# A change to a kernel

A Trainium2 kernel in Tile for eight cores. Each change is traced through the code before it is run; then its result is given, and at the end why.

## The kernel

This version passes the check below.

~~~python
import concourse.bass as bass
from concourse import mybir
F32 = mybir.dt.float32
BF = mybir.dt.bfloat16
FH = mybir.dt.float16
U32 = mybir.dt.uint32
I32 = mybir.dt.int32
ALU = mybir.AluOpType
AF = mybir.ActivationFunctionType
AX = mybir.AxisListType
C8 = ("core_a", "core_b", "hbm")
GROUPS = [list(range(8))]
BIG = 1.0e16
CAP = 384
NCH = CAP // 128
WIN = 208
LOS = (0, 48)
FORCE_DENSE = False
def input_shard_spec():
    return {"x": (C8, None), "adj": (C8, None)}
class K:
    pass
def kernel(tc, ins, outs):
    nc = tc.nc
    with (
        tc.sbuf_pool(name="cst", bufs=1) as cst,
        tc.sbuf_pool(name="wk", bufs=2) as wk,
        tc.sbuf_pool(name="wk4", bufs=4) as wk4,
        tc.tile_pool(name="ps", bufs=8, space=bass.MemoryType.PSUM) as psp,
        tc.tile_pool(name="dr", bufs=1, space=bass.MemoryType.DRAM) as dr,
    ):
        body(tc, nc, ins, outs[0], cst, wk, wk4, psp, dr)
def body(tc, nc, ins, out, cst, wk, wk4, psp, dr):
    v, s, t, g, sp = nc.vector, nc.scalar, nc.tensor, nc.gpsimd, nc.sync
    def psf():
        return psp.tile([128, 512], F32, name="psf", tag="ps")
    def psb():
        return psp.tile([128, 1024], BF, name="psb", tag="ps")
    def mm(o, l, r, first, last):
        t.matmul(o, l, r, start=first, stop=last)
    def T(name, shape, dt=BF, tag=None):
        return cst.tile(shape, dt, name=name, tag=tag or name)
    def cp(eng, o, i):
        if eng is s:
            s.copy(o, i)
        else:
            eng.tensor_copy(o, i)
    ET_ = mybir.EngineType
    plan = []
    def at(when, fn):
        plan.append((when, len(plan), fn))
    def run_plan():
        todo = sorted(plan, key=lambda e: (e[0], e[1]))
        plan.clear()
        with tc.manual_schedule(engines={ET_.PE, ET_.Activation, ET_.DVE}):
            for _, _, fn in todo:
                fn()
    s.preload_act_table_set("natural_log_exp_and_others")
    x0 = T("x0", [128, 2, 256])
    sp.dma_start(out=x0[:], in_=ins["x"][:, :].rearrange("(a p) c -> p a c", p=128))
    adj = T("adj", [128, 2, 2048])
    for a in range(2):
        for hf in range(2):
            sp.dma_start(
                out=adj[:, a, hf * 1024 : hf * 1024 + 1024],
                in_=ins["adj"][a * 128 : a * 128 + 128, hf * 1024 : hf * 1024 + 1024],
            )
    def load(name, shape, src, dt=BF, eng=sp):
        w = T(name, shape, dt)
        eng.dma_start(out=w[:], in_=src)
        return w
    nw = load("nw", [128, 2], ins["L0_gnn_node_w"][:, :].rearrange("(c p) o -> p (c o)", p=128))
    E = load("E", [128, 2, 256], ins["L0_gnn_edge_w"][:, :].rearrange("(c p) e -> p c e", p=128))
    fc1 = T("fc1", [128, 4, 2, 256])
    for e in range(0, 4, 2):
        sp.dma_start(out=fc1[:, e : e + 2, :, :], in_=ins["L0_ffn_fc1_w"][e : e + 2, :, :].rearrange("e (c p) i -> p e c i", p=128))
    g0b = load("g0b", [1, 256], ins["L0_gnn_bias"][:].unsqueeze(0))
    gt5 = T("gt5", [5, 256])
    sp.dma_start(out=gt5[0:4, :], in_=ins["L0_ffn_gate_w"][:, :])
    sp.dma_start(out=gt5[4:5, :], in_=ins["L0_ffn_thr_w"][:, :])
    W0 = load("W0", [128, 2, 256], ins["L0_gnn_weight"][:, :].rearrange("(c p) e -> p c e", p=128))
    fc2 = T("fc2", [128, 4, 2, 256])
    for e in range(0, 4, 2):
        sp.dma_start(out=fc2[:, e : e + 2, :, :], in_=ins["L0_ffn_fc2_w"][e : e + 2, :, :].rearrange("e (c p) o -> p e c o", p=128))
    lA = T("lA", [128, 2, 4, 32])
    lB = T("lB", [128, 256])
    v.memset(lA[:], 0.0)
    v.memset(lB[:], 0.0)
    for c in range(2):
        sp.dma_start(
            out=lA[:, c, :, 0:16],
            in_=ins["L0_ffn_lora_A"][:, c * 128 : c * 128 + 128, :].rearrange("e p r -> p e r"),
        )
    for e in range(4):
        sp.dma_start(out=lB[e * 32 : e * 32 + 16, :], in_=ins["L0_ffn_lora_B"][e, :, :])
    mx8 = load("mx8", [8, 256], ins["L1_ffn_mixer_w"][:, :])
    mxb = load("mxb", [1, 8], ins["L1_ffn_mixer_b"][:].unsqueeze(0))
    eb = load("eb", [8, 256], ins["L1_ffn_expert_biases"][:, :])
    Wk = T("Wk", [128, 2, 8, 64])
    Wv = T("Wv", [128, 2, 8, 64])
    Wq = T("Wq", [128, 2, 8, 64])
    Wo = T("Wo", [128, 4, 256])
    ew = T("ew", [128, 8, 2, 256])
    def l1_loads():
        v.memset(Wk[0:1, 0, 0, 0:1], 0.0)
        for w_, nm in ((Wk, "L1_gnn_Wks"), (Wv, "L1_gnn_Wvs")):
            for c in range(2):
                sp.dma_start(out=w_[:, c, :, :], in_=ins[nm][:, c * 128 : c * 128 + 128, :].rearrange("h p k -> p h k"))
        sp.dma_start(out=Wo[:], in_=ins["L1_gnn_Wo"][:, :, :].rearrange("(u w) k o -> (w k) u o", w=2))
        for c in range(2):
            sp.dma_start(out=Wq[:, c, :, :], in_=ins["L1_gnn_Wqs"][:, c * 128 : c * 128 + 128, :].rearrange("h p k -> p h k"))
        for k in range(0, 8, 2):
            sp.dma_start(out=ew[:, k : k + 2, :, :], in_=ins["L1_ffn_expert_weights"][k : k + 2, :, :].rearrange("e (c p) i -> p e c i", p=128))
    at(29.3, l1_loads)
    onesf = T("onesf", [128, 128], F32)
    onesb = T("onesb", [1, 128])
    epsc = T("epsc", [128, 1], F32)
    code = T("code", [128, 2048], FH)
    v.memset(onesf[:], 1.0)
    v.memset(epsc[:], 1e-5)
    v.memset(onesb[:], 1.0)
    identf = T("identf", [128, 128], F32)
    ident = T("ident", [128, 128])
    for q in range(4):
        g.iota(code[:, q * 512 : q * 512 + 512], pattern=[[1, 512]], base=1 + q * 512, channel_multiplier=0, allow_small_or_imprecise_dtypes=True)
        if q == 0:
            g.affine_select(identf[:], onesf[:], pattern=[[1, 128]], compare_op=ALU.is_equal, fill=0.0, base=0, channel_multiplier=-1)
    tri = T("tri", [128, 128], FH)
    nones = T("nones", [128, 32], F32)
    gc = T("gc", [128, 4], F32)
    halfm = T("halfm", [128, 2], FH)
    skc = T("skc", [128, NCH, 16], F32)
    ob64 = T("ob64", [128, 128], FH)
    dup = T("dup", [128, 4, 4, 32], FH)
    Pz = [[T(f"Pz{w}{i}", [128, 256]) for i in range(3)] for w in range(2)]
    v.memset(tri[:], 0.0)
    v.memset(nones[:], -1.0)
    v.memset(halfm[:], 0.0)
    v.memset(halfm[0:64, 0:1], 1.0)
    v.memset(halfm[64:128, 1:2], 1.0)
    for j in range(4):
        b = slice(j * 32, j * 32 + 32)
        for i, val in enumerate(((0.0, 0.0, WIN + 0.5, -1.0e6), (384.0, 128.0, 1.0e6, LOS[1] - 0.5))[j % 2]):
            v.memset(gc[b, i : i + 1], val)
    v.memset(ob64[:], 0.0)
    for j in range(2):
        v.memset(ob64[j * 64 : j * 64 + 64, j * 64 : j * 64 + 64], 1.0)
    for w in range(2):
        for i in range(3):
            if w == 0:
                v.memset(Pz[w][i][:, WIN:256], 0.0)
            else:
                v.memset(Pz[w][i][:, 0 : LOS[1]], 0.0)
    def consts1():
        for j in range(4):
            b = slice(j * 32, j * 32 + 32)
            g.affine_select(
                tri[b, b], (nones if j % 2 else onesf)[b, 0:32], pattern=[[1, 32]],
                compare_op=ALU.is_ge if j % 2 else ALU.is_gt, fill=0.0, base=0, channel_multiplier=-1,
            )
        g.iota(skc[:], pattern=[[-128, NCH], [1, 16]], base=0, channel_multiplier=-1, allow_small_or_imprecise_dtypes=True)
    ln = {}
    def ln_stats(key, xt, aa):
        for a in aa:
            st = T(f"st{key}{a}", [128, 6], F32)
            v.bn_stats(out=st[:], in_=xt[:, a, :])
            ln[key, a] = st
    def ln_stats2(key, aa):
        for a in aa:
            mv = T(f"mv{key}{a}", [128, 2], F32)
            v.bn_aggr(out=mv[:], in_=ln[key, a][:])
            rs = T(f"rs{key}{a}", [128, 1], F32)
            s.activation(rs[:], mv[:, 1:2], AF.Ln, bias=epsc[:])
            s.activation(rs[:], rs[:], AF.Exp, scale=-0.5)
            ln[key, a] = (mv, rs)
    def ln_apply(key, xt, xn, aa):
        for a in aa:
            mv, rs = ln[key, a]
            v.tensor_scalar(
                out=xn[:, a, :], in0=xt[:, a, :], scalar1=mv[:, 0:1], scalar2=rs[:],
                op0=ALU.subtract, op1=ALU.mult,
            )
    def rowsT(xn, xT, aa, eng):
        p = psb()
        n = len(aa) * 128
        for c in range(2):
            for i, a in enumerate(aa):
                o = c * n + i * 128
                t.transpose(p[:, o : o + 128], xn[:, a, c * 128 : c * 128 + 128], ident[:])
        cp(eng, xT[:, :, aa[0] * 128 : aa[0] * 128 + n], p[:, 0 : 2 * n].rearrange("p (c r) -> p c r", c=2))
    def wpiece(w_flat, srcs, b, eng, scale=None):
        p = psb()
        for i, sr in enumerate(srcs):
            t.transpose(p[:, i * 128 : i * 128 + 128], sr, ident[:])
        o = w_flat[:, b * 128 : (b + len(srcs)) * 128]
        if scale is not None and eng is s:
            s.mul(o, p[:, 0 : len(srcs) * 128], scale)
        elif scale is not None:
            v.tensor_scalar(out=o, in0=p[:, 0 : len(srcs) * 128], scalar1=scale, scalar2=None, op0=ALU.mult)
        else:
            cp(eng, o, p[:, 0 : len(srcs) * 128])
    def wt_at(when, step, name, srcs, outshape, engs=(s,), scale=None):
        w = T(name, outshape)
        axes = " ".join(f"x{i}" for i in range(len(outshape) - 1))
        flat = w[:].rearrange(f"p {axes} -> p ({axes})")
        for n, b in enumerate(range(0, len(srcs), 4)):
            at(when + n * step, lambda b=b, n=n: wpiece(flat, srcs[b : b + 4], b, engs[n % len(engs)], scale))
        return w
    xn0 = T("xn0", [128, 2, 256])
    xnT0 = T("xnT0", [128, 2, 256])
    lg = T("lg", [128, 2], F32)
    def ident_():
        v.tensor_copy(ident[:], identf[:])
    at(9.5, ident_)
    at(11.0, lambda: ln_stats(0, x0, (0, 1)))
    at(11.5, lambda: ln_stats2(0, (0, 1)))
    at(12.7, lambda: ln_apply(0, x0, xn0, (0, 1)))
    at(14.2, lambda: rowsT(xn0, xnT0, (0, 1), s))
    def logits():
        plg = psf()
        for a in range(2):
            for c in range(2):
                mm(plg[:, a : a + 1], xnT0[:, c, a * 128 : a * 128 + 128], nw[:, c : c + 1], c == 0, c == 1)
        s.copy(lg[:], plg[:, 0:2])
    at(15.0, logits)
    ag0 = dr.tile([2048, 256], BF, name="ag0")
    lgall = T("lgall", [128, 8, 2], F32)
    cand = T("cand", [128, 2, 32], FH)
    cand2 = T("cand2", [128, 2, 32], FH)
    J = T("J", [128, 2, 17], FH)
    rowsum = T("rowsum", [128, 2], F32)
    junk = T("junk", [128, 2048])
    deg = T("deg", [128, 2], F32)
    degh = T("degh", [128, 2], FH)
    off = T("off", [128, 2], F32)
    off1 = T("off1", [128, 2], F32)
    end = T("end", [128, 2], F32)
    vals = T("vals", [128, 2, 4, 512], FH, tag="UT1")
    R = T("R", [128, 2, CAP], FH)
    slot1 = code[:, 0:CAP]
    idx = [T(f"idx{a}", [128, NCH, 2], U32) for a in range(2)]
    def seg_mul(a, q, eng):
        sl = slice(q * 512, q * 512 + 512)
        eng.tensor_tensor(out=vals[:, a, q, :], in0=adj[:, a, sl], in1=code[:, sl], op=ALU.mult)
    def seg_max(a, q):
        v.max(out=cand[:, a, q * 8 : q * 8 + 8], in_=vals[:, a, q, :])
    def top16(a):
        v.max(out=J[:, a, 0:8], in_=cand[:, a, :])
        v.match_replace(out=cand2[:, a, :], in_to_replace=J[:, a, 0:8], in_values=cand[:, a, :], imm_value=0.0)
        v.max(out=J[:, a, 8:16], in_=cand2[:, a, :])
        has = wk.tile([128, 16], F32, name="has")
        v.tensor_scalar(out=has[:], in0=J[:, a, 0:16], scalar1=0.5, scalar2=0.0, op0=ALU.is_gt, op1=ALU.add, accum_out=deg[:, a : a + 1])
        v.tensor_copy(degh[:, a : a + 1], deg[:, a : a + 1])
    Jp = [T(f"Jp{a}", [128, 2, 17], FH) for a in range(2)]
    def slots(a):
        poff = psf()
        mm(poff[:, 0:1], tri[:], degh[:, a : a + 1], True, True)
        v.tensor_scalar(out=off[:, a : a + 1], in0=poff[:, 0:1], scalar1=gc[:, 0:1], scalar2=None, op0=ALU.add)
        v.tensor_scalar(out=off1[:, a : a + 1], in0=off[:, a : a + 1], scalar1=1.0, scalar2=None, op0=ALU.add)
        v.tensor_add(end[:, a : a + 1], off[:, a : a + 1], deg[:, a : a + 1])
        v.tensor_copy(J[:, a, 16:17], off[:, a : a + 1])
        cl = wk.tile([128, CAP], FH, name="cl")
        v.tensor_scalar(out=cl[:], in0=slot1, scalar1=off1[:, a : a + 1], scalar2=end[:, a : a + 1], op0=ALU.max, op1=ALU.min)
        v.tensor_tensor(
            out=Jp[a][:], in0=J[:, a, :].unsqueeze(1).to_broadcast([128, 2, 17]),
            in1=halfm[:].unsqueeze(2).to_broadcast([128, 2, 17]), op=ALU.mult,
        )
        v.tensor_tensor(out=R[:, a, :], in0=cl[:], in1=slot1, op=ALU.is_equal)
    psl = {}
    def select(a):
        psel = psf()
        psl[a] = psel
        for c in range(NCH):
            mm(psel[:, c * 34 : c * 34 + 34], R[:, a, c * 128 : c * 128 + 128], Jp[a][:].rearrange("p h k -> p (h k)"), True, True)
    def indices(a):
        pv = psl[a][:, 0 : NCH * 34].rearrange("p (c h k) -> p c h k", c=NCH, h=2)
        oh = wk.tile([128, NCH, 2, 16], F32, name="oh")
        for c in range(1):
            v.tensor_tensor(
                out=oh[:], in0=skc[:].unsqueeze(2).to_broadcast([128, NCH, 2, 16]),
                in1=pv[:, :, :, 16:17].to_broadcast([128, NCH, 2, 16]), op=ALU.add,
            )
        v.scalar_tensor_tensor(out=oh[:], in0=oh[:], scalar=0.0, in1=pv[:, :, :, 0:16], op0=ALU.is_equal, op1=ALU.mult)
        codes = wk.tile([128, NCH, 2], F32, name="codes")
        v.tensor_reduce(out=codes[:], in_=oh[:], axis=AX.X, op=ALU.add)
        v.tensor_scalar(out=codes[:], in0=codes[:], scalar1=-1.0, scalar2=0.0, op0=ALU.add, op1=ALU.max)
        v.tensor_scalar(out=idx[a][:], in0=codes[:], scalar1=2047.0, scalar2=None, op0=ALU.min)
    for q in range(4):
        at(12.0 + q, lambda q=q: seg_mul(0, q, g if q == 3 else v))
        at(12.1 + q, lambda q=q: seg_max(0, q))
    at(15.05, lambda: seg_mul(1, 0, g))
    at(15.06, consts1)
    for q in range(1, 4):
        at(15.07 + q * 0.01, lambda q=q: seg_mul(1, q, g))
    at(16.0, lambda: top16(0))
    at(16.8, lambda: seg_max(1, 0))
    at(17.0, lambda: slots(0))
    at(18.5, lambda: select(0))
    at(18.6, lambda: seg_max(1, 1))
    at(18.7, lambda: indices(0))
    at(20.5, lambda: seg_max(1, 2))
    at(20.6, lambda: seg_max(1, 3))
    at(20.7, lambda: top16(1))
    at(22.0, lambda: slots(1))
    at(23.0, lambda: select(1))
    at(23.4, lambda: indices(1))
    for a in range(2):
        at(12.75 + 2.1 * a, lambda a=a: s.activation(junk[:], adj[:, a, :], AF.Copy, accum_out=rowsum[:, a : a + 1]))
    M0 = T("M0", [128, 2, 256])
    qt0 = T("qt0", [128, 2, 256])
    x0b = T("x0b", [128, 2, 256], F32)
    ET = wt_at(16.0, 1, "ET", [E[:, dc, c * 128 : c * 128 + 128] for c in range(2) for dc in range(2)], [128, 2, 256])
    def m0_():
        pm = psf()
        for dc in range(2):
            for c in range(2):
                mm(pm[:, dc * 256 : dc * 256 + 256], ET[:, c, dc * 128 : dc * 128 + 128], ET[:, c, :], c == 0, c == 1)
        s.mul(M0[:].rearrange("p c e -> p (c e)"), pm[:], -1.0)
    def qt0_():
        pq = psf()
        for ec in range(2):
            for dc in range(2):
                mm(pq[:, ec * 256 : ec * 256 + 256], M0[:, dc, ec * 128 : ec * 128 + 128], xnT0[:, dc, :], dc == 0, dc == 1)
        s.copy(qt0[:].rearrange("p c r -> p (c r)"), pq[:])
    def x0b_():
        pb = psf()
        mm(pb[:, 0:256], onesb[:], g0b[:], True, True)
        for a in range(2):
            v.tensor_tensor(out=x0b[:, a, :], in0=x0[:, a, :], in1=pb[:, 0:256], op=ALU.add)
    at(17.5, m0_)
    at(18.0, qt0_)
    at(29.1, x0b_)
    nd = {}
    na = T("na", [128, 2], F32)
    def node1():
        m1 = wk.tile([128, 1], F32, name="m1")
        v.reduce_max(out=m1[:], in_=lgall[:].rearrange("p r a -> p (r a)"), axis=AX.X)
        pt = psf()
        t.transpose(pt[0:1, 0:128], m1[:], identf[:])
        nd["pt"] = pt
    def node2():
        m2 = wk.tile([1, 1], F32, name="m2")
        v.tensor_reduce(out=m2[:], in_=nd["pt"][0:1, 0:128], axis=AX.X, op=ALU.max, negate=True)
        pt2 = psf()
        mm(pt2[:, 0:1], onesf[0:1, :], m2[:], True, True)
        nd["pt2"] = pt2
    def node3():
        nmax = wk.tile([128, 1], F32, name="nmax")
        v.tensor_copy(nmax[:], nd["pt2"][:, 0:1])
        ex = wk.tile([128, 16], F32, name="ex")
        es = wk.tile([128, 1], F32, name="es")
        s.activation(ex[:], lgall[:].rearrange("p r a -> p (r a)"), AF.Exp, bias=nmax[:], accum_out=es[:])
        s.activation(na[:], lg[:], AF.Exp, bias=nmax[:])
        pt3 = psf()
        mm(pt3[:, 0:1], onesf[:], es[:], True, True)
        nd["pt3"] = pt3
    def node4():
        rt = wk.tile([128, 1], F32, name="rt")
        v.reciprocal(rt[:], nd["pt3"][:, 0:1])
        v.tensor_scalar(out=na[:], in0=na[:], scalar1=rt[:], scalar2=None, op0=ALU.mult)
    at(27.35, node1)
    at(27.55, node2)
    at(27.9, node3)
    at(28.6, node4)
    selfc = T("selfc", [128, 2], F32)
    selfn = T("selfn", [128, 2], F32)
    spos = T("spos", [128, 2], F32)
    flag = T("flag", [128, 1], I32)
    nf = T("nf", [128, 1], F32)
    offw = T("offw", [128, 2, 3], F32)
    offwh = T("offwh", [128, 2, 3], FH)
    ck = {}
    def selfcode():
        pv = nc.vector.partition_id()
        for a in range(2):
            sj = wk.tile([128, 128], F32, name="sj")
            v.tensor_tensor_reduce(
                out=sj[:], in0=identf[:], in1=code[:, bass.ds(pv * 256 + a * 128, 128)], scale=1.0, scalar=0.0,
                op0=ALU.mult, op1=ALU.add, accum_out=selfc[:, a : a + 1],
            )
    def windows():
        v.tensor_scalar(out=offw[:, :, 0], in0=off[:], scalar1=gc[:, 1:2], scalar2=1.0, op0=ALU.subtract, op1=ALU.add)
        v.tensor_scalar(out=offw[:, :, 1], in0=end[:], scalar1=gc[:, 1:2], scalar2=None, op0=ALU.subtract)
    def rowinfo():
        for a in range(2):
            has = wk.tile([128, 16], F32, name="has2")
            v.tensor_scalar(out=has[:], in0=J[:, a, 0:16], scalar1=selfc[:, a : a + 1], scalar2=0.0, op0=ALU.is_equal, op1=ALU.add, accum_out=selfn[:, a : a + 1])
            has = wk.tile([128, 16], F32, name="has3")
            v.tensor_scalar(out=has[:], in0=J[:, a, 0:16], scalar1=selfc[:, a : a + 1], scalar2=0.0, op0=ALU.is_gt, op1=ALU.add, accum_out=spos[:, a : a + 1])
        v.tensor_add(offw[:, :, 2], offw[:, :, 0], spos[:])
        v.tensor_copy(offwh[:], offw[:])
        ptot = psf()
        mm(ptot[:, 0:2], ob64[:], degh[:], True, True)
        pd = psf()
        for j in range(4):
            mm(pd[:, j * 6 : j * 6 + 6], dup[:, j, :, :].rearrange("p w m -> p (w m)"), offwh[:].rearrange("p a k -> p (a k)"), True, True)
        ck["tot"], ck["pd"] = ptot, pd
    def complete():
        bad = wk.tile([128, 10], F32, name="bad")
        v.tensor_tensor(out=bad[:, 0:2], in0=rowsum[:], in1=deg[:], op=ALU.not_equal)
        v.tensor_scalar(out=bad[:, 2:4], in0=selfn[:], scalar1=1.0, scalar2=None, op0=ALU.not_equal)
        v.tensor_scalar(out=bad[:, 4:6], in0=offw[:, :, 1], scalar1=gc[:, 2:3], scalar2=None, op0=ALU.is_gt)
        v.tensor_scalar(out=bad[:, 6:8], in0=offw[:, :, 0], scalar1=1.0, scalar2=gc[:, 3:4], op0=ALU.subtract, op1=ALU.is_lt)
        v.tensor_scalar(out=bad[:, 8:10], in0=ck["tot"][:, 0:2], scalar1=CAP + 0.5, scalar2=None, op0=ALU.is_gt)
        nbad = wk.tile([128, 1], F32, name="nbad")
        v.tensor_reduce(out=nbad[:], in_=bad[:], axis=AX.X, op=ALU.add)
        pbad = psf()
        mm(pbad[:, 0:1], onesf[:], nbad[:], True, True)
        ck["bad"] = pbad
    def flags():
        v.tensor_scalar(out=flag[:], in0=ck["bad"][:, 0:1], scalar1=0.0, scalar2=None, op0=ALU.is_gt)
        if FORCE_DENSE:
            v.memset(flag[:], 1)
        v.tensor_scalar(out=nf[:], in0=flag[:], scalar1=-1.0, scalar2=1.0, op0=ALU.mult, op1=ALU.add)
    maskA = T("maskA", [128, 2, 256])
    maskD = [[T(f"maskD{ti}{w}", [128, WIN]) for w in range(2)] for ti in range(4)]
    dsc = T("dsc", [128, 4, 2, 3], F32)
    def mask0(a):
        cl = wk.tile([128, 256], FH, name="cl0")
        v.tensor_scalar(out=cl[:], in0=code[:, 0:256], scalar1=offw[:, a, 0:1], scalar2=offw[:, a, 1:2], op0=ALU.max, op1=ALU.min)
        ne = wk.tile([128, 256], FH, name="ne0")
        v.tensor_tensor(out=ne[:], in0=cl[:], in1=code[:, 0:256], op=ALU.not_equal)
        v.tensor_scalar(out=maskA[:, a, :], in0=ne[:], scalar1=BIG, scalar2=None, op0=ALU.mult)
    def mask1(ti, w):
        a, j = ti // 2, (ti % 2) * 2 + w
        sl = code[:, LOS[w] : LOS[w] + WIN]
        md = maskD[ti][w]
        cl = wk.tile([128, WIN], FH, name="cl1")
        g.tensor_scalar(out=cl[:], in0=sl, scalar1=dsc[:, j, a, 0:1], scalar2=dsc[:, j, a, 1:2], op0=ALU.max, op1=ALU.min)
        dd = wk.tile([128, WIN], FH, name="dd1")
        g.tensor_tensor(out=dd[:], in0=cl[:], in1=sl, op=ALU.subtract)
        g.tensor_tensor(out=dd[:], in0=dd[:], in1=dd[:], op=ALU.mult)
        eq = wk.tile([128, WIN], BF, name="eq1")
        g.tensor_scalar(out=eq[:], in0=dd[:], scalar1=0.5, scalar2=BIG, op0=ALU.is_gt, op1=ALU.mult)
        sb = wk.tile([128, WIN], BF, name="sb1")
        g.tensor_scalar(out=sb[:], in0=sl, scalar1=dsc[:, j, a, 2:3], scalar2=-0.01, op0=ALU.is_equal, op1=ALU.mult)
        g.tensor_tensor(out=md[:], in0=eq[:], in1=sb[:], op=ALU.add)
    at(22.9, selfcode)
    at(27.4, windows)
    at(27.6, lambda: mask0(0))
    at(28.0, rowinfo)
    at(28.4, complete)
    at(28.9, flags)
    at(29.2, lambda: v.tensor_copy(dsc[:].rearrange("p j a k -> p (j a k)"), ck["pd"][:, 0:24]))
    at(30.4, lambda: mask0(1))
    at(21.9, lambda: v.tensor_copy(dup[:], identf[:].rearrange("p (j m) -> p j m", j=4).unsqueeze(2).to_broadcast([128, 4, 4, 32])))
    gwT = T("gwT", [128, 2, 8])
    mwT = T("mwT", [128, 2, 8])
    BFm = T("BFm", [128, 256])
    def gates():
        p = psb()
        for c in range(2):
            t.transpose(p[:, c * 8 : c * 8 + 5], gt5[:, c * 128 : c * 128 + 128], ident[0:5, 0:5])
        s.copy(gwT[:, :, 0:5], p[:, 0:16].rearrange("p (c k) -> p c k", c=2)[:, :, 0:5])
    def mixers():
        p = psb()
        for c in range(2):
            t.transpose(p[:, c * 8 : c * 8 + 8], mx8[:, c * 128 : c * 128 + 128], ident[0:8, 0:8])
        s.copy(mwT[:].rearrange("p c k -> p (c k)"), p[:, 0:16])
    def bfm():
        pbf = psf()
        for e in range(4):
            for oc in range(2):
                mm(pbf[e * 32 : e * 32 + 32, 0:256], BT[:, oc, e * 32 : e * 32 + 32], fc2T[:, oc, e, :], oc == 0, oc == 1)
        s.copy(BFm[:], pbf[:, 0:256])
    at(19.9, gates)
    at(44.9, mixers)
    fc1T = wt_at(18.7, 0.75, "fc1T", [fc1[:, e, hc, ic * 128 : ic * 128 + 128] for e in range(4) for ic in range(2) for hc in range(2)], [128, 4, 2, 256])
    fc2T = wt_at(23.5, 0.8, "fc2T", [fc2[:, e, dc, oc * 128 : oc * 128 + 128] for oc in range(2) for e in range(4) for dc in range(2)], [128, 2, 4, 256])
    BT = wt_at(27.45, 1, "BT", [lB[:, oc * 128 : oc * 128 + 128] for oc in range(2)], [128, 2, 128])
    at(34.0, bfm)
    WkT = wt_at(38.6, 3.2, "WkT", [Wk[:, dc, 2 * u : 2 * u + 2, :].rearrange("p h k -> p (h k)") for u in range(4) for dc in range(2)], [128, 4, 256], scale=-0.125)
    WvT = wt_at(40.2, 3.2, "WvT", [Wv[:, dc, 2 * u : 2 * u + 2, :].rearrange("p h k -> p (h k)") for u in range(4) for dc in range(2)], [128, 4, 256])
    Wvo = T("Wvo", [128, 2, 8, 256])
    def wvo(h, eng):
        u, rows = h // 2, slice((h % 2) * 64, (h % 2) * 64 + 64)
        p = psf()
        for dc in range(2):
            mm(p[:, dc * 256 : dc * 256 + 256], WvT[rows, u, dc * 128 : dc * 128 + 128], Wo[rows, u, :], True, True)
        cp(eng, Wvo[:, :, h, :], p[:].rearrange("p (c o) -> p c o", c=2))
    def exchange0():
        with tc.collective(replica_groups=GROUPS, shared_outs=[ag0[:], lgall[:]], sems=2) as cc:
            r0, r1 = cc.sems
            i0 = cc.remote_dma_broadcast_einops(
                ag0[:].rearrange("(r a p) c -> r a p c", r=8, p=128), xn0[:], remote_sem=r0, repeat="R p a c -> S R a p c"
            )
            i1 = cc.remote_dma_broadcast_einops(lgall[:], lg[:], remote_sem=r1, repeat="R p a -> S p R a")
            cc.wait_inc(r0, i0, acquire=[ag0[:]])
            cc.wait_inc(r1, i1, acquire=[lgall[:]])
    def gather(name, src, a, hf, gs):
        gt = T(f"{name}{a}{hf}", [128, NCH, 256], tag=f"gat{a * 2 + hf}")
        for c in range(NCH):
            g.indirect_dma_start(
                out=gt[:, c, :], out_offset=None, in_=src,
                in_offset=bass.IndirectOffsetOnAxis(ap=idx[a][:, c, hf : hf + 1], axis=0),
            )
        gs[a * 2 + hf] = gt
    g0 = {}
    at(15.2, exchange0)
    at(20.4, lambda: [gather("ga", ag0[:], 0, hf, g0) for hf in range(2)])
    at(24.8, lambda: [gather("ga", ag0[:], 1, hf, g0) for hf in range(2)])
    run_plan()
    rv = nc.values_load(flag[0:1, 0:1], min_val=0, max_val=1)
    def dense(lvl, src, qt):
        nh = 1 if lvl == 0 else 8
        with tc.sbuf_pool(name=f"dn{lvl}", bufs=1) as dn:
            xr = dn.tile([128, 16, 256], BF, name="xr")
            sp.dma_start(out=xr[:], in_=src[:].rearrange("(j p) c -> p j c", p=128))
            xT = dn.tile([128, 2, 2048], BF, name="xT")
            for j in range(0, 16, 4):
                p = psb()
                for c in range(2):
                    for jj in range(4):
                        o = c * 512 + jj * 128
                        t.transpose(p[:, o : o + 128], xr[:, j + jj, c * 128 : c * 128 + 128], ident[:])
                for c in range(2):
                    v.tensor_copy(xT[:, c, j * 128 : j * 128 + 512], p[:, c * 512 : c * 512 + 512])
            mk = dn.tile([128, 2048], BF, name="mk")
            sm = dn.tile([128, 2048], F32, name="dsm")
            P = dn.tile([128, 2048], BF, name="dP")
            mn4 = dn.tile([128, 4], F32, name="mn4")
            mn = dn.tile([128, 1], F32, name="dmn")
            rsum = dn.tile([128, 1], F32, name="drs")
            for a in range(2):
                if lvl == 0:
                    v.tensor_scalar(out=mk[:], in0=adj[:, a, :], scalar1=0.0, scalar2=BIG, op0=ALU.is_le, op1=ALU.mult)
                else:
                    ey = dn.tile([128, 2048], BF, name="ey", tag="ep")
                    v.tensor_scalar(out=ey[:], in0=code[:], scalar1=selfc[:, a : a + 1], scalar2=None, op0=ALU.is_equal)
                    v.tensor_tensor(out=mk[:], in0=adj[:, a, :], in1=ey[:], op=ALU.max)
                    v.tensor_scalar(out=mk[:], in0=mk[:], scalar1=-BIG, scalar2=BIG, op0=ALU.mult, op1=ALU.add)
                    v.tensor_scalar(out=ey[:], in0=ey[:], scalar1=-0.01, scalar2=None, op0=ALU.mult)
                    v.tensor_tensor(out=mk[:], in0=mk[:], in1=ey[:], op=ALU.add)
                UTd = dn.tile([128, nh, 2, 128], BF, name="UTd")
                for h in range(nh):
                    lq = dn.tile([128, 2, 128], BF, name="lq")
                    for ec in range(2):
                        i = qt(a, h, ec)
                        o = lq[:, ec, :]
                        if lvl:
                            o = o.rearrange("p (w r) -> p w r", w=4)
                        v.tensor_copy(o, i)
                    for b in range(4):
                        ps = psf()
                        for ec in range(2):
                            mm(ps[:], lq[:, ec, :], xT[:, ec, b * 512 : b * 512 + 512], ec == 0, ec == 1)
                        v.tensor_tensor_reduce(
                            out=sm[:, b * 512 : b * 512 + 512], in0=ps[:], in1=mk[:, b * 512 : b * 512 + 512], scale=1.0, scalar=3.0e38,
                            op0=ALU.add, op1=ALU.min, accum_out=mn4[:, b : b + 1],
                        )
                    v.tensor_reduce(out=mn[:], in_=mn4[:], axis=AX.X, op=ALU.min)
                    s.activation(P[:], sm[:], AF.Exp, bias=mn[:], scale=-1.0, accum_out=rsum[:])
                    v.reciprocal(rsum[:], rsum[:])
                    v.tensor_scalar(out=P[:], in0=P[:], scalar1=rsum[:], scalar2=None, op0=ALU.mult)
                    if lvl == 0:
                        v.tensor_tensor(out=P[:], in0=P[:], in1=adj[:, a, :], op=ALU.mult)
                    PT = dn.tile([128, 16, 128], BF, name="dPT", tag="ep")
                    for j in range(0, 16, 8):
                        p = psb()
                        for jj in range(8):
                            t.transpose(p[:, jj * 128 : jj * 128 + 128], P[:, (j + jj) * 128 : (j + jj) * 128 + 128], ident[:])
                        s.copy(PT[:, j : j + 8, :].rearrange("p j r -> p (j r)"), p[:])
                    pu = psf()
                    for dc in range(2):
                        for j in range(16):
                            mm(pu[:, dc * 128 : dc * 128 + 128], xr[:, j, dc * 128 : dc * 128 + 128], PT[:, j, :], j == 0, j == 15)
                    v.tensor_copy(UTd[:, h, :, :], pu[:, 0:256].rearrange("p (c r) -> p c r", c=2))
                po = psf()
                for h in range(nh):
                    for dc in range(2):
                        mm(po[:, 0:256], UTd[:, h, dc, :], W0[:, dc, :] if lvl == 0 else Wvo[:, dc, h, :], h == 0 and dc == 0, h == nh - 1 and dc == 1)
                if lvl == 0:
                    v.scalar_tensor_tensor(out=x0b[:, a, :], in0=po[:, 0:256], scalar=na[:, a : a + 1], in1=x0b[:, a, :], op0=ALU.mult, op1=ALU.add)
                else:
                    v.tensor_tensor(out=x2[:, a, :], in0=x2[:, a, :], in1=po[:, 0:256], op=ALU.add)
    with tc.If(rv > 0):
        dense(0, ag0, lambda a, h, ec: qt0[:, ec, a * 128 : a * 128 + 128])
    x1 = T("x1", [128, 2, 256], F32)
    x2 = T("x2", [128, 2, 256], F32)
    xts = {}
    st = {}
    def make_xt(key, gs, ti, eng):
        p = psb()
        for c in range(NCH):
            for ec in range(2):
                o = ec * CAP + c * 128
                t.transpose(p[:, o : o + 128], gs[ti][:, c, ec * 128 : ec * 128 + 128], ident[:])
        xt = wk4.tile([128, 2, CAP], BF, name="xt")
        cp(eng, xt[:].rearrange("p c r -> p (c r)"), p[:, 0 : 2 * CAP])
        xts[key, ti] = xt
    def soft_min(key, ps, mask, n):
        sm = wk4.tile([128, 256], F32, name="sm")
        mn = wk4.tile([128, 1], F32, name="mn")
        v.tensor_tensor_reduce(out=sm[:, 0:n], in0=ps, in1=mask, scale=1.0, scalar=3.0e38, op0=ALU.add, op1=ALU.min, accum_out=mn[:])
        pe = wk4.tile([128, 256], BF, name="pe")
        rsum = wk4.tile([128, 1], F32, name="rsum")
        s.activation(pe[:, 0:n], sm[:, 0:n], AF.Exp, bias=mn[:], scale=-1.0, accum_out=rsum[:])
        st[key] = (pe, rsum)
    def soft_norm(key, out, n):
        pe, rsum = st.pop(key)
        ri = wk4.tile([128, 1], F32, name="ri")
        v.reciprocal(ri[:], rsum[:])
        v.tensor_scalar(out=out, in0=pe[:, 0:n], scalar1=ri[:], scalar2=nf[:], op0=ALU.mult, op1=ALU.mult)
    def a0_scores(a):
        ps = psf()
        for j in range(4):
            for ec in range(2):
                r = a * 128 + j * 32
                w = j % 2
                mm(ps[j * 32 : j * 32 + 32, 0:256], qt0[:, ec, r : r + 32], xts[0, a * 2 + j // 2][:, ec, w * 128 : w * 128 + 256], ec == 0, ec == 1)
        soft_min((0, a), ps[:, 0:256], maskA[:, a, :], 256)
    def a0_norm(a):
        P = wk.tile([128, 256], BF, name="P0")
        soft_norm((0, a), P[:], 256)
        st["P0", a] = P
    def a0_T(a):
        P = st.pop(("P0", a))
        p = psb()
        for c in range(2):
            t.transpose(p[:, c * 128 : c * 128 + 128], P[:, c * 128 : c * 128 + 128], ident[:])
        PT = wk.tile([128, 2, 128], BF, name="PT0")
        v.tensor_copy(PT[:].rearrange("p c r -> p (c r)"), p[:, 0:256])
        st["PT0", a] = PT
    def a0_U(a):
        PT = st.pop(("PT0", a))
        pu = psf()
        for j in range(4):
            w = j % 2
            for dc in range(2):
                o = dc * 128 + j * 32
                for c in range(2):
                    mm(pu[:, o : o + 32], g0[a * 2 + j // 2][:, w + c, dc * 128 : dc * 128 + 128], PT[:, c, j * 32 : j * 32 + 32], c == 0, c == 1)
        UT = wk.tile([128, 2, 128], BF, name="UT0")
        s.copy(UT[:].rearrange("p c r -> p (c r)"), pu[:, 0:256])
        po = psf()
        for dc in range(2):
            mm(po[:, 0:256], UT[:, dc, :], W0[:, dc, :], dc == 0, dc == 1)
        v.scalar_tensor_tensor(out=x1[:, a, :], in0=po[:, 0:256], scalar=na[:, a : a + 1], in1=x0b[:, a, :], op0=ALU.mult, op1=ALU.add)
    xn1 = T("xn1", [128, 2, 256])
    xnT1 = T("xnT1", [128, 2, 256])
    hT = T("hT", [128, 4, 2, 256], tag="fc2")
    wg = T("wg", [128, 2, 4], F32)
    def gating1(a):
        pg = psf()
        st["pg", a] = pg
        for c in range(2):
            mm(pg[:, 0:5], xnT1[:, c, a * 128 : a * 128 + 128], gwT[:, c, 0:5], c == 0, c == 1)
    def gating2(a):
        pg = st.pop(("pg", a))
        gm = wk.tile([128, 1], F32, name="gm")
        v.tensor_reduce(out=gm[:], in_=pg[:, 0:4], axis=AX.X, op=ALU.max)
        t5 = wk.tile([128, 5], F32, name="t5")
        v.tensor_scalar(out=t5[:, 4:5], in0=pg[:, 4:5], scalar1=-1.0, scalar2=None, op0=ALU.mult)
        v.tensor_scalar(out=t5[:, 0:4], in0=pg[:, 0:4], scalar1=gm[:], scalar2=None, op0=ALU.subtract)
        s.activation(t5[:], t5[:], AF.Exp)
        st["t5", a] = t5
    def gating3(a):
        t5 = st.pop(("t5", a))
        den = wk.tile([128, 2], F32, name="den")
        v.tensor_reduce(out=den[:, 0:1], in_=t5[:, 0:4], axis=AX.X, op=ALU.add)
        v.tensor_scalar(out=den[:, 1:2], in0=t5[:, 4:5], scalar1=4.0, scalar2=4.0, op0=ALU.mult, op1=ALU.add)
        v.reciprocal(den[:], den[:])
        wgt = wk.tile([128, 4], F32, name="wgt")
        v.tensor_scalar(out=wgt[:], in0=t5[:, 0:4], scalar1=den[:, 0:1], scalar2=den[:, 1:2], op0=ALU.mult, op1=ALU.subtract)
        ws = wk.tile([128, 1], F32, name="ws")
        v.tensor_scalar(out=wgt[:], in0=wgt[:], scalar1=0.0, scalar2=0.0, op0=ALU.max, op1=ALU.add, accum_out=ws[:])
        v.scalar_tensor_tensor(out=ws[:], in0=ws[:], scalar=0.0, in1=ws[:], op0=ALU.is_equal, op1=ALU.add)
        v.reciprocal(ws[:], ws[:])
        v.tensor_scalar(out=wg[:, a, :], in0=wgt[:], scalar1=ws[:], scalar2=None, op0=ALU.mult)
    def hidden(a, e2):
        ph = psf()
        for e in range(2):
            for hc in range(2):
                o = (e * 2 + hc) * 128
                for ic in range(2):
                    mm(ph[:, o : o + 128], fc1T[:, e2 * 2 + e, ic, hc * 128 : hc * 128 + 128], xnT1[:, ic, a * 128 : a * 128 + 128], ic == 0, ic == 1)
        o = hT[:, e2 * 2 : e2 * 2 + 2, :, a * 128 : a * 128 + 128].rearrange("p e c r -> p (e c) r")
        i = ph[:].rearrange("p (u r) -> p u r", u=4)
        if e2 == 0:
            s.activation(o, i, AF.Relu)
        else:
            v.tensor_relu(o, i)
    def lora(a):
        plo = psf()
        for e in range(4):
            for hc in range(2):
                mm(plo[:, e * 32 : e * 32 + 32], hT[:, e, hc, a * 128 : a * 128 + 128], lA[:, hc, e, :], hc == 0, hc == 1)
        low = wk.tile([128, 4, 32], BF, name="low")
        v.tensor_tensor(
            out=low[:], in0=plo[:, 0:128].rearrange("p (e r) -> p e r", r=32),
            in1=wg[:, a, :].unsqueeze(2).to_broadcast([128, 4, 32]), op=ALU.mult,
        )
        p = psb()
        t.transpose(p[:, 0:128], low[:].rearrange("p e r -> p (e r)"), ident[:])
        loT = wk.tile([128, 128], BF, name="loT")
        s.copy(loT[:], p[:, 0:128])
        pf = psf()
        mm(pf[:, 0:256], loT[:], BFm[:], True, True)
        v.tensor_tensor(out=x2[:, a, :], in0=x1[:, a, :], in1=pf[:, 0:256], op=ALU.add)
    xn2 = T("xn2", [128, 2, 256])
    xnT2 = T("xnT2", [128, 2, 256])
    for a in range(2):
        b = 29.6 + 5.8 * a
        at(b - 2.6, lambda a=a: make_xt(0, g0, a * 2, s))
        at(b + 0.3, lambda a=a: make_xt(0, g0, a * 2 + 1, s))
        at(b + 1.3, lambda a=a: a0_scores(a))
        at(b + 3.0, lambda a=a: a0_norm(a))
        at(b + 3.6, lambda a=a: a0_T(a))
        at(b + 4.3, lambda a=a: a0_U(a))
        at(b + 6.5, lambda a=a: ln_stats(1, x1, (a,)))
        at(b + 6.7, lambda a=a: ln_stats2(1, (a,)))
        at(b + 7.9, lambda a=a: ln_apply(1, x1, xn1, (a,)))
        at(b + 8.3, lambda a=a: rowsT(xn1, xnT1, (a,), s))
        at(b + 9.2, lambda a=a: gating1(a))
        at(b + 9.3, lambda a=a: hidden(a, 0))
        at(b + 9.5, lambda a=a: gating2(a))
        at(b + 9.8, lambda a=a: hidden(a, 1))
        at(b + 10.2, lambda a=a: gating3(a))
        at(b + 11.2, lambda a=a: lora(a))
        at(b + 13.5, lambda a=a: ln_stats(2, x2, (a,)))
        at(b + 13.7, lambda a=a: ln_stats2(2, (a,)))
        at(b + 14.9, lambda a=a: ln_apply(2, x2, xn2, (a,)))
        at(b + 15.3, lambda a=a: rowsT(xn2, xnT2, (a,), s))
    for h in range(8):
        at(45.5 + 1.0 * h, lambda h=h: wvo(h, s if h % 2 else v))
    for ti in range(4):
        for w in range(2):
            at(31.0, lambda ti=ti, w=w: mask1(ti, w))
    ag1 = dr.tile([2048, 256], BF, name="ag1")
    def exchange1():
        with tc.collective(replica_groups=GROUPS, shared_outs=[ag1[:]], sems=2) as cc:
            agv = ag1[:].rearrange("(r a p) c -> r a p c", r=8, p=128)
            incs = []
            for a in range(2):
                incs.append(cc.remote_dma_broadcast_einops(agv[:, a, :, :], xn2[:, a, :], remote_sem=cc.sems[a], repeat="R p c -> S R p c"))
            for a in range(2):
                cc.wait_inc(cc.sems[a], incs[a], acquire=[ag1[:]])
    qT = T("qT", [128, 4, 256])
    qt1 = T("qt1", [128, 2, 8, 8, 32])
    g1 = {}
    def q_(a, u2):
        p = psf()
        for u in range(2):
            for dc in range(2):
                mm(p[:, u * 128 : u * 128 + 128], Wq[:, dc, 4 * u2 + 2 * u : 4 * u2 + 2 * u + 2, :].rearrange("p h k -> p (h k)"), xnT2[:, dc, a * 128 : a * 128 + 128], dc == 0, dc == 1)
        cp(s if u2 else v, qT[:, 2 * u2 : 2 * u2 + 2, a * 128 : a * 128 + 128], p[:, 0:256].rearrange("p (u r) -> p u r", u=2))
    def qt_(a, h):
        u, rows = h // 2, slice((h % 2) * 64, (h % 2) * 64 + 64)
        p = psf()
        for ec in range(2):
            mm(p[:, ec * 128 : ec * 128 + 128], WkT[rows, u, ec * 128 : ec * 128 + 128], qT[rows, u, a * 128 : a * 128 + 128], True, True)
        cp(s if h % 2 else v, qt1[:, :, a * 4 : a * 4 + 4, h, :], p[:, 0:256].rearrange("p (e j r) -> p e j r", e=2, j=4))
    at(52.0, exchange1)
    for a in range(2):
        b = 47.0 + 5.8 * a
        for u2 in range(2):
            at(b, lambda a=a, u2=u2: q_(a, u2))
        for h in range(8):
            at(b + 0.8 + 0.4 * h, lambda a=a, h=h: qt_(a, h))
    ewT = wt_at(54.5, 0.5, "ewT", [ew[:, k, oc, ic * 128 : ic * 128 + 128] for ic in range(2) for k in range(8) for oc in range(2)], [128, 2, 8, 256], engs=(s, v))
    at(53.0, lambda: [gather("gb", ag1[:], ti // 2, ti % 2, g1) for ti in range(4)])
    run_plan()
    with tc.If(rv > 0):
        dense(1, ag1, lambda a, h, ec: qt1[:, ec, 4 * a : 4 * a + 4, h, :])
    UT1 = T("UT1", [128, 2, 8, 256])
    x3 = T("x3", [128, 2, 256], F32)
    def b_scores(n):
        ti, w, gg = n // 4, (n // 2) % 2, n % 2
        lo = w * 128 + LOS[w]
        ps = psf()
        for ec in range(2):
            mm(ps[:, 0:WIN], qt1[:, ec, ti * 2 + w, gg * 4 : gg * 4 + 4, :].rearrange("p h r -> p (h r)"), xts[1, ti][:, ec, lo : lo + WIN], ec == 0, ec == 1)
        st["ps", n] = ps
    def b_min(n):
        ti, w = n // 4, (n // 2) % 2
        soft_min((1, n), st.pop(("ps", n))[:, 0:WIN], maskD[ti][w][:], WIN)
    def b_norm(n):
        w = (n // 2) % 2
        P = Pz[w][((n // 4) * 2 + n % 2) % 3]
        soft_norm((1, n), P[:, LOS[w] : LOS[w] + WIN], WIN)
        st["P1", n] = P
    def b_T(n):
        if n % 2 == 0:
            st["pT"] = psb()
        p = st["pT"]
        P = st.pop(("P1", n))
        for c in range(2):
            o = c * 256 + (n % 2) * 128
            t.transpose(p[:, o : o + 128], P[:, c * 128 : c * 128 + 128], ident[:])
    def b_PT(n, eng):
        PT = wk4.tile([128, 2, 256], BF, name="PT1")
        cp(eng, PT[:].rearrange("p c r -> p (c r)"), st["pT"][:, 0:512])
        st["PT1", n // 2] = PT
    def b_U(ti):
        for dc in range(2):
            pu = psf()
            for w in range(2):
                for c in range(2):
                    mm(pu[:, w * 256 : w * 256 + 256], g1[ti][:, w + c, dc * 128 : dc * 128 + 128], st["PT1", ti * 2 + w][:, c, :], c == 0, c == 1)
            cp(
                s if dc else v, UT1[:, dc, :, ti * 64 : ti * 64 + 64].rearrange("p h (w r) -> p w h r", w=2),
                pu[:].rearrange("p (w h r) -> p w h r", w=2, h=8),
            )
    def b_out(a, h2):
        if h2 == 0:
            st["po", a] = psf()
        po = st["po", a]
        for h in range(2 * h2, 2 * h2 + 2):
            for dc in range(2):
                mm(po[:, 0:256], UT1[:, dc, h, a * 128 : a * 128 + 128], Wvo[:, dc, h, :], h == 0 and dc == 0, h == 7 and dc == 1)
        if h2 == 3:
            v.tensor_tensor(out=x3[:, a, :], in0=x2[:, a, :], in1=po[:, 0:256], op=ALU.add)
    xn3 = T("xn3", [128, 2, 256])
    xnT3 = T("xnT3", [128, 2, 256])
    ce = T("ce", [128, 2, 8], F32)
    cT = T("cT", [8, 256])
    fin = T("fin", [128, 2, 256])
    def mix1(a):
        pg = psf()
        for c in range(2):
            mm(pg[:, 0:8], xnT3[:, c, a * 128 : a * 128 + 128], mwT[:, c, :], c == 0, False)
        mm(pg[:, 0:8], onesb[:], mxb[:], False, True)
        st["pm", a] = pg
    def mix2(a):
        pg = st.pop(("pm", a))
        gm = wk.tile([128, 1], F32, name="gm2")
        v.tensor_reduce(out=gm[:], in_=pg[:, 0:8], axis=AX.X, op=ALU.max, negate=True)
        ws = wk.tile([128, 1], F32, name="ws2")
        s.activation(ce[:, a, :], pg[:, 0:8], AF.Exp, bias=gm[:], accum_out=ws[:])
        st["ws", a] = ws
    def mix3(a):
        ws = st.pop(("ws", a))
        v.reciprocal(ws[:], ws[:])
        v.tensor_scalar(out=ce[:, a, :], in0=ce[:, a, :], scalar1=ws[:], scalar2=None, op0=ALU.mult)
        cb = wk.tile([128, 8], BF, name="cb")
        v.tensor_copy(cb[:], ce[:, a, :])
        p = psb()
        t.transpose(p[0:8, 0:128], cb[:], ident[:])
        s.copy(cT[:, a * 128 : a * 128 + 128], p[0:8, 0:128])
    def mix4(a):
        pb = psf()
        mm(pb[:, 0:256], cT[:, a * 128 : a * 128 + 128], eb[:], True, True)
        v.tensor_tensor(out=x3[:, a, :], in0=x3[:, a, :], in1=pb[:, 0:256], op=ALU.add)
    def zmm(a, kp):
        pz = psf()
        for dc in range(2):
            mm(pz[:], xnT3[:, dc, a * 128 : a * 128 + 128], ewT[:, dc, kp * 2 : kp * 2 + 2, :].rearrange("p k o -> p (k o)"), dc == 0, dc == 1)
        st["z", a, kp] = pz
    def zacc(a, kp):
        pz = st.pop(("z", a, kp))
        for k in range(2):
            last = kp == 3 and k == 1
            v.scalar_tensor_tensor(
                out=(fin if last else x3)[:, a, :], in0=pz[:, k * 256 : k * 256 + 256], scalar=ce[:, a, kp * 2 + k : kp * 2 + k + 1],
                in1=x3[:, a, :], op0=ALU.mult, op1=ALU.add,
            )
    for ti in range(4):
        at(4 * ti - 3.2, lambda ti=ti: make_xt(1, g1, ti, s))
        at(4 * ti + 5.6, lambda ti=ti: b_U(ti))
    for n in range(16):
        at(n - 1.5, lambda n=n: b_scores(n))
        at(n - 0.5, lambda n=n: b_min(n))
        at(n + 0.6, lambda n=n: b_norm(n))
        at(n + 0.8, lambda n=n: b_T(n))
        if n % 2:
            at(n + 0.9, lambda n=n: b_PT(n, s if n % 4 == 1 else v))
    for a in range(2):
        b = 8 * a + 10.5
        for h2 in range(4):
            at(b + 0.6 * h2, lambda a=a, h2=h2: b_out(a, h2))
        at(b + 2.2, lambda a=a: ln_stats(3, x3, (a,)))
        at(b + 2.4, lambda a=a: ln_stats2(3, (a,)))
        at(b + 3.6, lambda a=a: ln_apply(3, x3, xn3, (a,)))
        at(b + 4.0, lambda a=a: rowsT(xn3, xnT3, (a,), s))
        at(b + 4.7, lambda a=a: mix1(a))
        at(b + 4.8, lambda a=a: mix2(a))
        for kp in range(4):
            at(b + 5.0 + kp * 0.8, lambda a=a, kp=kp: zmm(a, kp))
            at(b + 5.9 + kp * 0.8, lambda a=a, kp=kp: zacc(a, kp))
        at(b + 5.85, lambda a=a: mix3(a))
        at(b + 7.0, lambda a=a: mix4(a))
    every = T("every", [128, 2, 8, 256], tag="qt1")
    def exchange2():
        with tc.collective(replica_groups=GROUPS, shared_outs=[every[:]], sems=2) as cc:
            incs = []
            for a in range(2):
                incs.append(cc.remote_dma_broadcast_einops(every[:, a, :, :], fin[:, a, :], remote_sem=cc.sems[a], repeat="R p c -> S p R c"))
            for a in range(2):
                cc.wait_inc(cc.sems[a], incs[a], acquire=[every[:, a, :, :]])
    at(100, exchange2)
    run_plan()
    ov = out[:, :].rearrange("(r a p) c -> p r a c", r=8, p=128)
    for a in range(2):
        sp.dma_start(out=ov[:, :, a, :], in_=every[:, a, :, :])
~~~

## The check

Each version is built for the chip and then run in the instruction-level simulator with its race detector on. The run must end, and the outputs must be finite and agree with the reference within bounds. A version can fail by a data race, a semaphore race, a deadlock, NaN or inf, wrong values, a read of memory that it has not written, or a refusal by the build. The simulator fills memory that was never written with NaN and refuses most reads of bytes that still belong to an earlier tile. Tile gives a tile its slot at its first write; tiles of one tag take their slots in the order in which the code first writes them, while other ready work may be reordered; a deadlock over slots is found when the kernel is built. The race detector takes semaphore waits and drains, with what follows from them, as order. Queue order serves between TensorE's matmuls and transposes, except in the row-tile case below; on another engine it does not order a compute instruction's write after an earlier compute instruction's read, whatever the distance. It also counts as data races, when nothing orders them, two engines on one PSUM bank and 32-partition quadrant, reads included; two matmuls from different row tiles of one tiling mode into one bank and quadrant; and two Pool instructions in which different Q7 cores both read or both write the same 16 partitions, the cores being counted from each operand's start partition. A wait on an engine's compute instruction covers its earlier compute instructions. Most reads of SBUF or PSUM bytes last written under another tensor's name are refused, padding included.

## Change 1, to the kernel above

~~~diff
--- before.py
+++ after.py
@@ -421,6 +421,16 @@
         ne = wk.tile([128, 256], FH, name="ne0")
         v.tensor_tensor(out=ne[:], in0=cl[:], in1=code[:, 0:256], op=ALU.not_equal)
         v.tensor_scalar(out=maskA[:, a, :], in0=ne[:], scalar1=BIG, scalar2=None, op0=ALU.mult)
+    def mask1v(ti, w):
+        a, j = ti // 2, (ti % 2) * 2 + w
+        sl = code[:, LOS[w] : LOS[w] + WIN]
+        cl = wk.tile([128, WIN], FH, name="cl1v")
+        v.tensor_scalar(out=cl[:], in0=sl, scalar1=dsc[:, j, a, 0:1], scalar2=dsc[:, j, a, 1:2], op0=ALU.max, op1=ALU.min)
+        sb = wk.tile([128, WIN], BF, name="sb1v")
+        v.tensor_scalar(out=sb[:], in0=sl, scalar1=dsc[:, j, a, 2:3], scalar2=-0.01, op0=ALU.is_equal, op1=ALU.mult)
+        ne = wk.tile([128, WIN], BF, name="ne1v")
+        v.tensor_tensor(out=ne[:], in0=cl[:], in1=sl, op=ALU.not_equal)
+        v.scalar_tensor_tensor(out=maskD[ti][w][:], in0=ne[:], scalar=BIG, in1=sb[:], op0=ALU.mult, op1=ALU.add)
     def mask1(ti, w):
         a, j = ti // 2, (ti % 2) * 2 + w
         sl = code[:, LOS[w] : LOS[w] + WIN]
@@ -499,8 +509,6 @@
     at(15.2, exchange0)
     at(20.4, lambda: [gather("ga", ag0[:], 0, hf, g0) for hf in range(2)])
     at(24.8, lambda: [gather("ga", ag0[:], 1, hf, g0) for hf in range(2)])
-    run_plan()
-    rv = nc.values_load(flag[0:1, 0:1], min_val=0, max_val=1)
     def dense(lvl, src, qt):
         nh = 1 if lvl == 0 else 8
         with tc.sbuf_pool(name=f"dn{lvl}", bufs=1) as dn:
@@ -573,8 +581,16 @@
                     v.scalar_tensor_tensor(out=x0b[:, a, :], in0=po[:, 0:256], scalar=na[:, a : a + 1], in1=x0b[:, a, :], op0=ALU.mult, op1=ALU.add)
                 else:
                     v.tensor_tensor(out=x2[:, a, :], in0=x2[:, a, :], in1=po[:, 0:256], op=ALU.add)
-    with tc.If(rv > 0):
-        dense(0, ag0, lambda a, h, ec: qt0[:, ec, a * 128 : a * 128 + 128])
+    regs = {}
+    def fallback0():
+        regs["rv"] = nc.values_load(flag[0:1, 0:1], min_val=0, max_val=1)
+        with tc.If(regs["rv"] > 0):
+            dense(0, ag0, lambda a, h, ec: qt0[:, ec, a * 128 : a * 128 + 128])
+    def fallback1():
+        with tc.If(regs["rv"] > 0):
+            dense(1, ag1, lambda a, h, ec: qt1[:, ec, 4 * a : 4 * a + 4, h, :])
+    at(30.45, fallback0)
+    at(61.0, fallback1)
     x1 = T("x1", [128, 2, 256], F32)
     x2 = T("x2", [128, 2, 256], F32)
     xts = {}
@@ -722,10 +738,13 @@
         at(b + 14.9, lambda a=a: ln_apply(2, x2, xn2, (a,)))
         at(b + 15.3, lambda a=a: rowsT(xn2, xnT2, (a,), s))
     for h in range(8):
-        at(45.5 + 1.0 * h, lambda h=h: wvo(h, s if h % 2 else v))
-    for ti in range(4):
-        for w in range(2):
-            at(31.0, lambda ti=ti, w=w: mask1(ti, w))
+        at(52.2 + 0.9 * h, lambda h=h: wvo(h, s if h % 2 else v))
+    for i in range(8):
+        ti, w = i // 2, i % 2
+        if i < 6:
+            at((31.0, 34.2, 37.2, 40.0, 43.2, 49.0)[i], lambda ti=ti, w=w: mask1v(ti, w))
+        else:
+            at(30.9, lambda ti=ti, w=w: mask1(ti, w))
     ag1 = dr.tile([2048, 256], BF, name="ag1")
     def exchange1():
         with tc.collective(replica_groups=GROUPS, shared_outs=[ag1[:]], sems=2) as cc:
@@ -757,11 +776,8 @@
             at(b, lambda a=a, u2=u2: q_(a, u2))
         for h in range(8):
             at(b + 0.8 + 0.4 * h, lambda a=a, h=h: qt_(a, h))
-    ewT = wt_at(54.5, 0.5, "ewT", [ew[:, k, oc, ic * 128 : ic * 128 + 128] for ic in range(2) for k in range(8) for oc in range(2)], [128, 2, 8, 256], engs=(s, v))
+    ewT = wt_at(55.5, 0.5, "ewT", [ew[:, k, oc, ic * 128 : ic * 128 + 128] for ic in range(2) for k in range(8) for oc in range(2)], [128, 2, 8, 256], engs=(s, v))
     at(53.0, lambda: [gather("gb", ag1[:], ti // 2, ti % 2, g1) for ti in range(4)])
-    run_plan()
-    with tc.If(rv > 0):
-        dense(1, ag1, lambda a, h, ec: qt1[:, ec, 4 * a : 4 * a + 4, h, :])
     UT1 = T("UT1", [128, 2, 8, 256])
     x3 = T("x3", [128, 2, 256], F32)
     def b_scores(n):
@@ -854,31 +870,33 @@
                 out=(fin if last else x3)[:, a, :], in0=pz[:, k * 256 : k * 256 + 256], scalar=ce[:, a, kp * 2 + k : kp * 2 + k + 1],
                 in1=x3[:, a, :], op0=ALU.mult, op1=ALU.add,
             )
+    A0, U = 63.0, 0.8
     for ti in range(4):
-        at(4 * ti - 3.2, lambda ti=ti: make_xt(1, g1, ti, s))
-        at(4 * ti + 5.6, lambda ti=ti: b_U(ti))
+        at(A0 + (4 * ti - 3.2) * U, lambda ti=ti: make_xt(1, g1, ti, s))
+        at(A0 + (4 * ti + 5.6) * U, lambda ti=ti: b_U(ti))
     for n in range(16):
-        at(n - 1.5, lambda n=n: b_scores(n))
-        at(n - 0.5, lambda n=n: b_min(n))
-        at(n + 0.6, lambda n=n: b_norm(n))
-        at(n + 0.8, lambda n=n: b_T(n))
+        at(A0 + (n - 1.5) * U, lambda n=n: b_scores(n))
+        at(A0 + (n - 0.5) * U, lambda n=n: b_min(n))
+        at(A0 + (n + 0.6) * U, lambda n=n: b_norm(n))
+        at(A0 + (n + 0.8) * U, lambda n=n: b_T(n))
         if n % 2:
-            at(n + 0.9, lambda n=n: b_PT(n, s if n % 4 == 1 else v))
+            at(A0 + (n + 0.9) * U, lambda n=n: b_PT(n, s if n % 4 == 1 else v))
     for a in range(2):
-        b = 8 * a + 10.5
+        b = A0 + (8 * a + 10.5) * U
         for h2 in range(4):
-            at(b + 0.6 * h2, lambda a=a, h2=h2: b_out(a, h2))
-        at(b + 2.2, lambda a=a: ln_stats(3, x3, (a,)))
-        at(b + 2.4, lambda a=a: ln_stats2(3, (a,)))
-        at(b + 3.6, lambda a=a: ln_apply(3, x3, xn3, (a,)))
-        at(b + 4.0, lambda a=a: rowsT(xn3, xnT3, (a,), s))
-        at(b + 4.7, lambda a=a: mix1(a))
-        at(b + 4.8, lambda a=a: mix2(a))
+            at(b + 0.5 * h2, lambda a=a, h2=h2: b_out(a, h2))
+        b += 2.0
+        at(b + 0.0, lambda a=a: ln_stats(3, x3, (a,)))
+        at(b + 0.4, lambda a=a: ln_stats2(3, (a,)))
+        at(b + 1.1, lambda a=a: ln_apply(3, x3, xn3, (a,)))
+        at(b + 1.5, lambda a=a: rowsT(xn3, xnT3, (a,), s))
+        at(b + 2.1, lambda a=a: mix1(a))
+        at(b + 2.2, lambda a=a: mix2(a))
         for kp in range(4):
-            at(b + 5.0 + kp * 0.8, lambda a=a, kp=kp: zmm(a, kp))
-            at(b + 5.9 + kp * 0.8, lambda a=a, kp=kp: zacc(a, kp))
-        at(b + 5.85, lambda a=a: mix3(a))
-        at(b + 7.0, lambda a=a: mix4(a))
+            at(b + 2.3 + kp * 0.8, lambda a=a, kp=kp: zmm(a, kp))
+            at(b + 3.2 + kp * 0.8, lambda a=a, kp=kp: zacc(a, kp))
+        at(b + 2.9, lambda a=a: mix3(a))
+        at(b + 4.0, lambda a=a: mix4(a))
     every = T("every", [128, 2, 8, 256], tag="qt1")
     def exchange2():
         with tc.collective(replica_groups=GROUPS, shared_outs=[every[:]], sems=2) as cc:
@@ -887,7 +905,7 @@
                 incs.append(cc.remote_dma_broadcast_einops(every[:, a, :, :], fin[:, a, :], remote_sem=cc.sems[a], repeat="R p c -> S p R c"))
             for a in range(2):
                 cc.wait_inc(cc.sems[a], incs[a], acquire=[every[:, a, :, :]])
-    at(100, exchange2)
+    at(82.5, exchange2)
     run_plan()
     ov = out[:, :].rearrange("(r a p) c -> p r a c", r=8, p=128)
     for a in range(2):
~~~

### Trace

1. Hunks in order.
   - `mask1v`: a VectorE form of `mask1`, with `wk` tags `cl1v`, `sb1v`, `ne1v`, writing `maskD[ti][w]`.
   - The first `run_plan()` and the `values_load` are removed.
   - `fallback0` at 30.45 and `fallback1` at 61.0 hold the load and both `tc.If` blocks.
   - `wvo` moves to 52.2 + 0.9h. Six masks go to VectorE at 31.0 to 49.0, and two stay on GpSimd at 30.9.
   - `ewT` moves to 55.5, and the second `run_plan()` and its If are removed.
   - The tail is put on the shared clock, `A0, U = 63.0, 0.8`, with new offsets for the layer norm, mixer and `zmm`/`zacc`.
   - `exchange2` moves from 100 to 82.5. It reads `fin` and fills `every` (tag `qt1`).

2. `mask1v` operands. `cl` is fp16 [128, 208], `ne` and `sb` are bf16, and all start at partition 0. The pointer scalars come from `dsc`, written at 29.2, before 31.0. `not_equal` gives 0 or 1, times BIG, plus -0.01 or 0, which is what `eq` plus `sb` gives in `mask1`. Clamped codes and bounds are small integers, exact in fp16. The two SBUF tensor inputs start in one quadrant, so the Trainium skill's condition for a VectorE hang (inputs in different quadrants) is not met.

3. Is every `maskD` written before its read? For i = 0..5 the writers are at 31.0, 34.2, 37.2, 40.0, 43.2 and 49.0; for i = 6, 7 at 30.9. The earliest `b_min` is n = 0 at 63 - 0.4 = 62.6. All eight precede it.

4. Does SBUF still hold? The new `wk` tags add 3 × 416 × 2 = 2,496 bytes per partition. The sum by tag, padded to 32 bytes:
   - `cst`: 137,056
   - `wk`: 8,448 × 2 = 16,896
   - `wk4`: 4,192 × 4 = 16,768
   - `dn1`: 8,192 + 8,192 + 4,096 + 8,192 + 4,096 + 4,096 + 4,096 + 512 + 96 = 41,568

   The total is 212,288. The Trainium skill's SBUF page gives 224 KiB less 16 KiB of scratch, about 208 KiB, or about 212,800 bytes usable. It fits by about 500 bytes.

5. `fallback0` at 30.45. `flag` and `nf` are written at 28.9, `na` at 28.6, `x0b` at 29.1 and `qt0` at 18.0, so all are ready. The reader of `x0b` is `a0_U(0)` at 33.9, after the If. `ck["pd"]` was drained at 29.2. Whether the builder takes a `values_load` and `tc.If` inside `manual_schedule` is not printed.

6. `fallback1` at 61.0. The last `wvo` is at 52.2 + 6.3 = 58.5; the last `qt_` is at 52.8 + 0.8 + 2.8 = 56.4 by its printed base, or earlier; `ag1` comes from `exchange1` at 52.0. The first reader of the adjusted `x2` is `b_out(0, 3)`, near 72.9. The order holds.

7. A correction of one figure in step 6: the base for a = 1 is 47.0 + 5.8 = 52.8, and 52.8 + 0.8 + 0.4 × 7 = 56.4, so "or earlier" drops out. The conclusion is unchanged.

8. `UT1` and the `vals` slot. `vals` is last read by `seg_max` at 20.6. `b_U(0)` first writes `UT1` at 63 + 4.48 = 67.48. `b_U(1)` at 70.68 precedes `b_out(0, 0)` at 71.4, and `b_U(3)` at 77.08 precedes `b_out(1, 0)` at 77.8. All heads are filled in time.

9. PSUM slots in the tail. Scores hold two tiles, `pT` one, `po` one and `pz` two, plus a transient: seven of eight. `b_T` for n = 2 (n + 0.8 = 2.8 units) follows `b_PT` for n = 1 (1.9 units), so `st["pT"]` is not replaced early. No cycle over slots appears.

10. Tail per half, after `b += 2.0`. For a = 0, b = 63 + 8.4 + 2 = 73.4. Statistics are at 73.4, after the last `b_out` at 72.9; `ln_apply` at 74.5; `mix1` at 75.5; `mix2` at 75.6; `mix3` at 76.3; `zacc` kp = 0 at 76.6, after `ce` is normalised. `mix4` and `zacc` kp = 1 share about 77.4; both add into `x3`, so their order does not matter. `zacc` kp = 3 writes `fin[:, 0, :]` at 79.0.

11. For a = 1, b = 63 + 18.5 × 0.8 + 2 = 79.8. `zmm` kp runs at 82.1, 82.9, 83.7, 84.5. `zacc` kp runs at 83.0, 83.8, 84.6, 85.4. Only `last = kp == 3 and k == 1` selects `fin`, so the only write of `fin[:, 1, :]` is traced at 85.4.

12. Is `exchange2` still after that write? `at(82.5, exchange2)`, and `todo = sorted(plan, key=lambda e: (e[0], e[1]))` puts 82.5 before 83.0 through 85.4. So `exchange2` is traced after `zmm(1, 0)` and before every `zacc` of a = 1. It issues the broadcast of `fin[:, 0, :]`, written at 79.0, and of `fin[:, 1, :]`, not written by anything so far.

13. Could a dependency move the read behind the write? Dependencies follow the order in which accesses are traced. With the read first, the later `zacc` becomes a write after a read and is held behind the broadcast, the opposite of what is needed. No manual dependency is printed. The old time, 100, was above every tail entry; 82.5 is not.

14. What do the bytes hold? `fin` is `T("fin", ...)`, a tag of its own in a one-buffer pool. Half a = 0 occupies bytes 0 to 511 of each row and half a = 1 bytes 512 to 1,023. No memset touches either half. The broadcast therefore reads 512 bytes per partition that nothing ever wrote, which the simulator fills with NaN. Without a stop there, the NaN would reach `every[:, 1, :, :]` and the output.

15. Weighing. Masks, fallbacks, slots and space close on the printed lines; the space margin is thin, and the If inside the manual schedule is only an open question. The order of `exchange2` against `zacc(1, 3)` is fixed by the sort keys on all eight cores, so the fault is certain. It is first met as a read of the never-written half of `fin`; NaN in the output is the same fault one stage later. Forecast: the version fails on that read.

Verdict before the run: it reads memory that it has not written, or goes out of bounds (chance of passing: 3 in 100).

### Result

The version read memory that it had not written, or went out of bounds.

~~~text
concourse.bass_interp.WorkerFailure: Worker process crashed during simulation: 1 (exit code 1)
Worker 1 raised RuntimeError: Attempt to read data for sbuf tensor fin_281 (id: 112) accessed memory that's uninitialized
~~~

## Trying a fix

Steps 12 and 14 found this fault. Worker 1 refuses a read of `fin_281`, the tensor `fin`, as uninitialized: `exchange2` at 82.5 broadcasts `fin[:, 1, :]` before `zacc(1, 3)` at 85.4. The set-off line is `at(82.5, exchange2)`; a repair needs a time above 85.4.

~~~diff
--- before.py
+++ after.py
@@ -906,5 +906,5 @@
             for a in range(2):
                 cc.wait_inc(cc.sems[a], incs[a], acquire=[every[:, a, :, :]])
-    at(82.5, exchange2)
+    at(86.0, exchange2)
     run_plan()
     ov = out[:, :].rearrange("(r a p) c -> p r a c", r=8, p=128)
~~~

At 86.0 `exchange2` sorts after every other tail entry, the last being `zacc(1, 3)` at 85.4, so both halves of `fin` are written when the broadcasts are traced. The patch adds no tile and no bytes, and `every` still follows the last read of `qt1`. The build already accepted both fallbacks inside the schedule. What remains is a race or a wrong value later in the tail that the early stop hid, which the recounted order makes unlikely. Chance of passing: 91 in 100.

The patched version passed the check.

The run confirms that placing `exchange2` after `zacc(1, 3)` clears the failure and that no further fault stops the check; the patched version was not run on a chip. The patch cures the fault. It gives up only the time 82.5 and keeps the masks, fallbacks and merged clock. "a repair needs a time above 85.4" is too strict: at an equal time, `len(plan)` would still sort `exchange2`, added later, behind `zacc(1, 3)`.

## Why change 1 failed

The broadcast's read of unwritten bytes is refused here: the rule comes from the check, and the order from the code. Before the change, time 100 stood far above the tail's last entry, 18.5 + 5.9 + 2.4 = 26.8. By the code's order a chip would be harmed too (not run): every core would broadcast stale SBUF bytes as half of its rows, and `every` goes to `out`.

The trace in hindsight. The forecast was right, by the right cause. Steps 11, 12 and 14 decided it and hold.

Step 9's "Scores hold two tiles" is too high in plan order: `b_min(n)` and `b_scores(n+1)` fall at the same time, and `b_min(n)` was added to `plan` earlier, so it is traced first and one score tile is live in that order. The listed sum is then six of eight, and it is an upper bound for that order: the last score tile is read at 74.6, before the first `zmm` at 75.7, so score tiles and `pz` are never held together. Step 6's "or earlier" was already corrected by step 7.

The SBUF sum recounts to 212,288 bytes, about 500 below the usable space of about 212,800. The patched version keeps the If inside `manual_schedule`, the VectorE masks and that space, so the doubts of steps 4 and 5 are settled for the build and the simulator. No step rested on left-out lines; step 5 left one builder question open.

To carry over. When entries of a sorted plan get new times, as when separately run plans are merged onto one clock, recompute the last time of each producer, including the final loop trip, and compare it with the time of each reader of its tile. A read traced before the write gets no dependency on it.
